# A change to a kernel

A Trainium2 kernel in raw Bass. Each change is traced through the code before it is run; then its result is given, and at the end why.

## The inputs

From the reference program:

~~~python
kernel_name = 'mk_seq_postln_d2_jaxref_r8_aa3fa8'
~~~

The reference program's inputs, by name, type and shape:

~~~text
L0_attn_x: float32 [4, 512, 128]
L0_attn_W_dkv: float32 [128, 32]
L0_attn_W_uk: float32 [32, 512]
L0_attn_W_uv: float32 [32, 512]
L0_attn_W_dq: float32 [128, 64]
L0_attn_W_uq: float32 [64, 512]
L0_attn_W_qr: float32 [64, 256]
L0_attn_W_kr: float32 [128, 32]
L0_attn_W_out: float32 [512, 128]
L0_attn_idx_wq: float32 [128, 256]
L0_attn_idx_wk: float32 [128, 64]
L0_attn_idx_w: float32 [4]
L0_attn_raw_delta: float32 [16]
L0_ffn_input_ids: int32 [2, 64]
L0_ffn_gate_w: float32 [16, 128]
L0_ffn_gate_b: float32 [16]
L0_ffn_w13: float32 [16, 128, 128]
L0_ffn_w2: float32 [16, 128, 64]
L0_ffn_w13_s: float32 [128, 128]
L0_ffn_w2_s: float32 [128, 64]
L1_attn_in_proj_w: float32 [512, 128]
L1_attn_conv_w: float32 [256, 1, 4]
L1_attn_conv_b: float32 [256]
L1_attn_x_proj_w: float32 [40, 256]
L1_attn_dt_proj_w: float32 [256, 8]
L1_attn_dt_proj_b: float32 [256]
L1_attn_A_log: float32 [256, 16]
L1_attn_D: float32 [256]
L1_attn_out_proj_w: float32 [128, 256]
L1_ffn_wg: float32 [128, 8]
L1_ffn_W: float32 [8, 128, 128]
L1_ffn_b: float32 [8, 128]
~~~

## The kernel

This version passes the check below. Parts that the changes do not touch are left out, as marked.

~~~python
from contextlib import ExitStack, contextmanager
import numpy as np
import concourse.bass as bass
from concourse import mybir
F32 = mybir.dt.float32
F16 = mybir.dt.float16
BF16 = mybir.dt.bfloat16
U32 = mybir.dt.uint32
ALU = mybir.AluOpType
ACT = mybir.ActivationFunctionType
AX = mybir.AxisListType
B, L, D = 4, 512, 128
P = 128
NT = L // P
NH, DH, DR, DC, DQ = 8, 64, 32, 32, 64
# ... lines 16 to 19 left out
NCOL = P // 4
# ... lines 21 to 33 left out
    def __init__(self, sem, per, unit=1, first=0):
        self.sem, self.per, self.unit, self.first, self.k = sem, per, unit, first, 0
    def up(self):
        self.k = self.k % self.per + 1
        return self.unit
    def now(self, b):
        return self.at(b, self.k)
    def at(self, b, k):
        row, ahead = b if isinstance(b, tuple) else (b, 0)
        return row * (self.per * self.unit) + (self.first + k + ahead * self.per) * self.unit
# ... lines 44 to 49 left out
def build(nc, x, w128, w64, consts, setup_c, out, at128, at64, atc, ats):
    with ExitStack() as ctx:
# ... lines 52 to 60 left out
        bank = [ctx.enter_context(nc.psum_tensor(f"bank{n}", [P, 512], F32)) for n in range(8)]
# ... lines 62 to 67 left out
        def piece(t, table, name):
            off, rows, shape = table[name]
            ap = t[0:rows, off:off + int(np.prod(shape))]
# ... lines 71 to 94 left out
        one = sb("one", [P, 1])
        two = sb("two", [P, 1])
# ... lines 97 to 127 left out
        QT = sb("QT", [P, 3, NCOL, NH])
        QBD = sb("QBD", [P, 3, NCOL, 4, NH])
# ... lines 130 to 138 left out
        PL = relu_s[:, 0:2, :].rearrange("p a (b c) -> p (a b) c", b=2)
# ... lines 140 to 170 left out
        SZ = sb("SZ", [P, 2, L])
        CV = sb("CV", [P, 2, L])
        U = sb("U", [P, 2, L])
# ... lines 174 to 195 left out
        GU_turn = (U[:, 0, :], U[:, 1, :], SZ[:, 0, :])
# ... lines 197 to 211 left out
        x_copied = signal("x_copied", 1)
# ... lines 213 to 251 left out
        sr_ps = signal("picked_scores_in_psum", NT)
        sr_d = signal("picked_scores_shifted", NT)
        pr_ok = signal("picked_probs_ready", NT)
        qt_ok = signal("query_columns_ready", NT)
        qbd_ok = signal("query_columns_spread", NT)
# ... lines 257 to 292 left out
        gm_ok = signal("gate_clamped", 9)
        gx_ok = signal("gate_in_sbuf", 9)
        ga_used = signal("gate_times_up_ready", 9)
        sg_ok = signal("gate_sigmoid_ready", 9)
        hu_ok = signal("hidden_ready", 9)
# ... lines 298 to 314 left out
        c_in = [signal(f"c_row_in_slot_{k}", DS // ROWS_AHEAD, 16) for k in range(ROWS_AHEAD)]
        dA_ok = signal("decay_ready", 2 * DS)
        dBu_ok = signal("drive_ready", DS)
        scan_ok = signal("states_ready", DS)
        hC_ok = signal("readout_ready", DS)
        ysum = signal("readout_summed", 2 * DS)
        yg_ok = signal("gated_ready", 1)
        op_ps = signal("scan_out_in_psum", 1)
        pm_ok = signal("gate_shifted", 1)
        pe_ok = signal("gate_exp_ready", 1)
        mk_ok = signal("choice_ready", 1)
        loc_ps = signal("slots_in_psum", 1)
        gate_ok = signal("gates_ready", 1)
        gT_ps = signal("gates_t_in_psum", 1)
        gT_sb = signal("gates_t_in_sbuf", 1)
        bias_ps = signal("bias_in_psum", 1)
        e_ps = signal("top1_out_in_psum", 2 * NT)
        e_used = signal("top1_out_used", 2 * NT)
        def weave(first, second):
            step = 0
            live = [first, second]
            while live:
                for g in list(live):
                    for _ in range(2 if g is second and step in TWICE else 1):
                        if g in live and next(g, "end") == "end":
                            live.remove(g)
                step += 1
        def both(first, second):
            while True:
                ended = [next(g, "end") == "end" for g in (first, second)]
                if all(ended):
                    return
                yield
        def turns(alone):
            return 3 if alone else 1
        first_bank = (5, 0, 2)
        def row_after(b):
# ... lines 352 to 357 stand in the diff
                for _ in range(NT * TILE_PHASES - 1):
                    next(tile_phases)
                    yield
                def row_end():
                    yield from tile_phases
                    yield from merges(b)
                yield from (row_end() if last else both(row_end(), keys(row_after(b))))
            weave(keys(0), iter(()))
            weave(attention(0), iter(()))
            close(0)
            for b in range(1, B - 1):
                weave(attention(b), rest(b - 1))
                close(b)
            weave(attention(B - 1, last=True), rest(B - 2))
            close(B - 1)
            weave(rest(B - 1, alone=True), iter(()))
        block = ctx.enter_context(nc.Block())
        @block.sync
        def _(sp):
            def load(b):
                sp.dma_start(X[:, :, :], x[b].rearrange("(n p) d -> p n d", p=P)).then_inc(x_in.sem, x_in.up())
            def keys(b):
                for _ in range(KEY_PHASES):
                    yield
            def tiles(b, last=False):
                if not last:
                    sp.wait_ge(x_copied.sem, x_copied.at(b, 1))
                    sp.sem_inc(hold_sp, 1)
                    load(b + 1)
                for i in range(NT):
                    for _ in range(3):
                        yield
                    sp.wait_ge(idx_ok.sem, idx_ok.at(b, i + 1))
                    sp.dma_start(idx_rows[i % 2].rearrange("(q j) -> q j", j=NREM), idxh[:, :]).then_inc(idx_st.sem, idx_st.up())
                    sp.wait_ge(idx_st.sem, idx_st.at(b, i + 1))
                    of_chunk = idx_rows[i % 2].rearrange("(b c x) -> c b x", b=4, c=4)
                    for c in range(4):
                        sp.dma_start(ib[:, c, :].rearrange("p (b x) -> p b x", b=4),
                                     of_chunk[c].unsqueeze(0).to_broadcast([P, 4, 2 * P])).then_inc(ib_in[c].sem, ib_in[c].up())
                    for _ in range(TILE_PHASES - 4):
# ... lines 398 to 403 left out
                    for a in range(4):
                        for bb in range(4):
                            p0 = 32 * a + 8 * bb
                            sp.dma_start(to[a, bb], RO[p0:p0 + 8, :, :]).then_inc(ro_st.sem, ro_st.up())
# ... lines 408 to 412 left out
            def merges(b):
                for _ in range(MERGE_PHASES):
                    yield
            def rest(b, alone=False):
                sp.wait_ge(rest_done.sem, rest_done.at(b, 0))
                for _ in range(ROUTE_PHASES):
# ... lines 419 to 425 left out
                for _ in range(EXPERT_PHASES - 2 + NORM_PHASES + SCAN_IN_PHASES - 4):
# ... lines 427 to 430 left out
                for n in range(DS):
                    if n == ROWS_AHEAD:
                        for _ in range(6):
# ... lines 434 to 443 left out
                for _ in range(ROWS_AHEAD + SCAN_OUT_PHASES + NORM_PHASES + TOP1_PHASES - 1):
# ... lines 445 to 460 left out
        def _(pe):
# ... lines 462 to 508 left out
            def tiles(b):
                for i in range(NT):
# ... lines 511 to 602 left out
                    def pick(c):
# ... lines 604 to 608 left out
                        for kt in range(i + 1):
                            n = round_of(i, c, kt)
                            pe.wait_ge(oh_ok.sem, oh_ok.at(b, n + 1))
                            for kind in range(2):
                                for part in range(3):
                                    for bb in range(4):
                                        m = mm(bank[2 + c % 2][32 * bb:32 * bb + 32, 256 * kind:256 * kind + 256],
                                               tparts[:, kt, part, 32 * kind:32 * kind + 32],
                                               onehot[:, n % 4, 256 * bb:256 * bb + 256],
# ... lines 618 to 637 left out
                    pe.wait_ge(qbd_ok.sem, qbd_ok.at(b, i + 1))
# ... lines 639 to 641 left out
                    for t in range(NCOL):
                        xx, a = t // 4, t % 4
                        for kind in range(3):
                            m = mm(bank[0][32 * a:32 * a + 32, 32 * xx:32 * xx + 32],
                                   QBD[:, kind, t, :, :].rearrange("p b h -> p (b h)"), GT[:, kind, t, :],
                                   start=(kind == 0), stop=(kind == 2))
                    m.then_inc(sr_ps.sem, sr_ps.up())
# ... lines 649 to 653 left out
                    for xx in range(8):
                        for bb in range(4):
                            m = mm(bank[0][32 * bb:32 * bb + 32, 256 + 32 * xx:288 + 32 * xx], PR[:, xx, :], of_bb[:, bb, :, :],
# ... lines 657 to 683 left out
            def rest(b, alone=False):
# ... lines 685 to 692 left out
                T, lag = turns(alone), 1 + alone
                def second(k):
                    pe.wait_ge(hu_ok.sem, hu_ok.at(b, k + 1))
# ... lines 696 to 702 left out
                for k in range(9):
                    if k >= T:
                        pe.wait_ge(ga_used.sem, ga_used.at(b, k - T + 1))
                    rows = P if k >= 1 else 64
                    k0 = first_bank[k % T]
                    wg = w("w1g")[:, k - 1, :] if k >= 1 else w("w1sg")
                    wu = w("w1u")[:, k - 1, :] if k >= 1 else w("w1su")
                    mm(bank[k0][0:rows, :], wg, XRT[:, :], start=True, stop=True).then_inc(ga_ps.sem, ga_ps.up())
                    mm(bank[k0 + 1][0:rows, :], wu, XRT[:, :], start=True, stop=True).then_inc(up_ps.sem, up_ps.up())
# ... lines 712 to 736 left out
                for _ in range(3):
# ... lines 738 to 749 left out
                for _ in range(5):
# ... lines 751 to 810 left out
                for _ in range(4):
# ... lines 812 to 829 left out
        def _(act):
# ... lines 831 to 837 left out
            def keys(b):
                act.wait_ge(xt_ps.sem, xt_ps.at(b, 1))
                A(XT[:, :], bank[0][:, :], ACT.Copy).then_inc(xt_sb.sem, xt_sb.up())
                yield
                for k, dst in enumerate((KI[:, :], QI[:, 0, :], QI[:, 1, :], CQ[:, :])):
                    act.wait_ge(proj_ps.sem, proj_ps.at(b, k + 1))
                    src = bank[1][0:64, :] if k == 3 else bank[1 + k][:, :]
                    A(dst, src, ACT.Copy).then_inc(proj_sb.sem, proj_sb.up())
# ... lines 846 to 851 left out
                A(KT[:, :], bank[1][:, :], ACT.Copy).then_inc(kt_sb.sem, kt_sb.up())
                yield
            def tiles(b):
                for i in range(NT):
# ... lines 856 to 872 left out
                    A(QAB[:, :, :, 0, :], bank[0][:, 256:512].rearrange("p (h c) -> p h c", h=NH).unsqueeze(1).to_broadcast([P, 2, NH, 32]),
                      ACT.Copy).then_inc(ql_ok.sem, ql_ok.up())
                    act.wait_ge(qa_ok.sem, qa_ok.at(b, i + 1))
                    A(QS[:, :, 0:HALF], QA[:, :, 1, HALF:DR], ACT.Copy)
                    A(QS[:, :, HALF:DR], QA[:, :, 1, 0:HALF], ACT.Copy, scale=-1.0).then_inc(qs_ok.sem, qs_ok.up())
# ... lines 878 to 882 left out
                    A(QBT[:, :, :].rearrange("p a c -> p (a c)"), bank[2][:, :], ACT.Copy).then_inc(qT_sb.sem, qT_sb.up())
                    if i == 0:
                        act.wait_ge(qT_ps.sem, qT_ps.at(b, 2))
                        A(QAT[:, :, :].rearrange("p a c -> p (a c)"), bank[3][:, :], ACT.Copy).then_inc(qT_sb.sem, qT_sb.up())
# ... lines 887 to 889 left out
                        if g == 1:
                            act.wait_ge(pt_ps.sem, pt_ps.at(b, 2 * i + 1))
                        for hh in range(4):
                            h = 4 * g + hh
                            sc = bank[2 + hh % 2][:, 256 * (hh // 2) + c0:256 * (hh // 2) + 224]
                            m = A(PL[:, hh, c0:224], sc, ACT.Exp, scale=SCALE, bias=nml[:, h:h + 1],
                                  accum_out=ll[:, h:h + 1])
                        m.then_inc(pl_ok.sem, pl_ok.up())
                    def local_out_t(g):
                        act.wait_ge(lt_ps.sem, lt_ps.at(b, 2 * i + g + 1))
                        if i >= 1:
                            act.wait_ge(ol_ps.sem, ol_ps.at(b, 2 * i + g - 1))
                        A(OLT[:, g, :], bank[4][:, 256 + P * g:256 + P * (g + 1)], ACT.Copy).then_inc(lt_sb.sem, lt_sb.up())
                    def local_keys(g):
                        act.wait_ge(pt_ps.sem, pt_ps.at(b, 2 * i + g + 1))
                        if g == 0 and i >= 1:
                            act.wait_ge(lt_ps.sem, lt_ps.at(b, 2 * i))
                        if g == 1:
                            act.wait_ge(lt_ps.sem, lt_ps.at(b, 2 * i + 1))
                        A(PLT1[0:W0, :, :].rearrange("p a c -> p (a c)"), bank[0][0:W0, :], ACT.Copy)
                        A(PLT2[:, :, :].rearrange("p a c -> p (a c)"), bank[1][:, :], ACT.Copy).then_inc(pt_sb.sem, pt_sb.up())
                    local_probs(0)
                    yield
                    if i >= 1:
                        act.wait_ge(oT_ps.sem, oT_ps.at(b, i))
                        A(OT[:, :, :].rearrange("p a c -> p (a c)"), bank[4][:, 256:512], ACT.Copy).then_inc(oT_sb.sem, oT_sb.up())
                    local_keys(0)
                    local_probs(1)
                    yield
                    local_out_t(0)
                    local_keys(1)
                    yield
                    def spread_query():
                        act.wait_ge(qt_ok.sem, qt_ok.at(b, i + 1))
                        if i >= 1:
                            act.wait_ge(sr_ps.sem, sr_ps.at(b, i))
                        for bb in range(4):
# ... lines 927 to 933 stand in the diff
                    yield
                    for c in range(4):
                        if c == 1 and i < NT - 1:
                            for h in range(2, 4):
                                index_relu(i + 1, h, h - 2)
                        act.wait_ge(oh_used.sem, oh_used.at(b, round_of(i, c + 1, 0)))
                        if i >= 1 and c == 0:
                            act.wait_ge(sr_ps.sem, sr_ps.at(b, i))
                        A(GT[:, 0, 8 * c:8 * c + 8, :].rearrange("p t j -> p (t j)"), bank[2 + c % 2][:, 0:256], ACT.Copy).then_inc(g_sb.sem, g_sb.up())
                        yield
                    yield
                    act.wait_ge(sr_d.sem, sr_d.at(b, i + 1))
                    A(PR[:, :, :], SRd[:, :, :], ACT.Exp, scale=SCALE).then_inc(pr_ok.sem, pr_ok.up())
                    yield
                    act.wait_ge(pbd_ps.sem, pbd_ps.at(b, i + 1))
                    for bb in range(4):
                        m = A(PBD[32 * bb:32 * bb + 32, :, :, bb, :],
                              bank[0][32 * bb:32 * bb + 32, 256:512].rearrange("p (x a h) -> p x a h", x=8, a=4), ACT.Copy)
                    m.then_inc(pbd_ok.sem, pbd_ok.up())
                    act.wait_ge(ro_ps.sem, ro_ps.at(b, i + 1))
                    if i >= 1:
                        act.wait_ge(ro_st.sem, ro_st.at(b, 16 * i))
                    else:
                        act.wait_ge(attn_done.sem, attn_done.at(b, 0))
                    A(RO[:, :, 0:DC], bank[1][:, 0:256].rearrange("p (x c) -> p x c", x=8), ACT.Copy).then_inc(ro_sb.sem, ro_sb.up())
                    yield
            def merges(b):
                yield
                act.wait_ge(dm_ok.sem, dm_ok.at(b, NT))
                A(em[:, :, :], dm[:, :, :], ACT.Exp, scale=SCALE).then_inc(em_ok.sem, em_ok.up())
                yield
                act.wait_ge(oT_ps.sem, oT_ps.at(b, NT))
                A(OT[:, :, :].rearrange("p a c -> p (a c)"), bank[4][:, 256:512], ACT.Copy).then_inc(oT_sb.sem, oT_sb.up())
                yield
            def norm_scale(b, k):
                act.wait_ge(var_ok.sem, var_ok.at(b, k))
                A(lnv[:, :], mv[:, :, 1], ACT.Ln, bias=eps[:, :]).then_inc(act2.sem, act2.up())
                act.wait_ge(act2.sem, act2.at(b, act2.k))
                A(rstd[:, :], lnv[:, :], ACT.Exp, scale=-0.5).then_inc(rstd_ok.sem, rstd_ok.up())
            def close(b):
                norm_scale(b, 1)
            def rest(b, alone=False):
                def clamped(src, dst, done):
                    low = floor[:, :][0:dst.shape[0], :]
                    A(dst, src, ACT.Relu, bias=low).then_inc(done.sem, done.up())
                def sigmoid_logs(dst):
                    low = floor[:, :][0:dst.shape[0], :]
                    A(dst, dst, ACT.Exp, scale=-1.0, bias=low).then_inc(act2.sem, act2.up())
                    act.wait_ge(act2.sem, act2.now(b))
                    A(dst, dst, ACT.Ln, bias=one[:, :][0:dst.shape[0], :]).then_inc(act2.sem, act2.up())
                    act.wait_ge(act2.sem, act2.now(b))
                def sigmoid(src, logs, dst, done):
                    clamped(src, logs, act2)
                    act.wait_ge(act2.sem, act2.now(b))
                    sigmoid_logs(logs)
                    A(dst, logs, ACT.Exp, scale=-1.0).then_inc(done.sem, done.up())
                act.wait_ge(rest_done.sem, rest_done.at(b, 0))
                act.wait_ge(rT_ps.sem, rT_ps.at(b, 1))
                A(XRT[:, :], bank[5][:, :], ACT.Copy).then_inc(rT_sb.sem, rT_sb.up())
                act.wait_ge(rl_ps.sem, rl_ps.at(b, 1))
                A(rt[:, 0, :, :], bank[7][:, 0:NT * NE].rearrange("p (n e) -> p n e", n=NT), ACT.Exp, scale=-1.0).then_inc(rl_e.sem, rl_e.up())
                yield
                T = turns(alone)
                for k in range(9):
                    rows = P if k >= 1 else 64
                    SGk, k0 = SG_turn[k % T], first_bank[k % T]
                    act.wait_ge(ga_ps.sem, ga_ps.at(b, k + 1))
# ... lines 1001 to 1009 stand in the diff
                    if k == 0:
                        act.wait_ge(comb_ok.sem, comb_ok.at(b, 1))
                    if k >= T:
                        act.wait_ge(hu_ok.sem, hu_ok.at(b, k - T + 1))
                    A(SGk[0:rows, 1, :], SGk[0:rows, 0, :], ACT.Exp, scale=-1.0).then_inc(sg_ok.sem, sg_ok.up())
                    if k == 0:
                        act.wait_ge(ct_ps.sem, ct_ps.at(b, 1))
                        A(CT[:, :], bank[7][0:NE, :], ACT.Copy).then_inc(ct_sb.sem, ct_sb.up())
                    yield
                yield
                norm_scale(b, 2)
                yield
                act.wait_ge(rT_ps.sem, rT_ps.at(b, 2))
                A(XRT[:, :], bank[5][:, :], ACT.Copy).then_inc(rT_sb.sem, rT_sb.up())
                yield
                for k in range(2):
                    act.wait_ge(xz_ps.sem, xz_ps.at(b, k + 1))
                    A(XP[:, k, DCONV - 1:], bank[5 + k][:, :], ACT.Copy).then_inc(xz_sb.sem, xz_sb.up())
                yield
                for k in range(2):
                    act.wait_ge(xz_ps.sem, xz_ps.at(b, k + 3))
                    sigmoid(bank[5 + k][:, :], ez[:, k, :], SZ[:, k, :], ze_ok)
                yield
                for j in range(2):
                    act.wait_ge(cv_ok.sem, cv_ok.at(b, j + 1))
                    sigmoid(CV[:, j, :], eu[:, j, :], U[:, j, :], ue_ok)
                yield
                yield
                act.wait_ge(xd_ps.sem, xd_ps.at(b, 1))
                A(XD[:, :], bank[7][0:40, :], ACT.Copy).then_inc(xd_sb.sem, xd_sb.up())
                yield
                yield
                for j in range(2):
                    act.wait_ge(dt_ps.sem, dt_ps.at(b, j + 1))
                    m = A(dt_x[:, j, :], bank[5 + j][:, :], ACT.Identity, bias=dtb2[:, j:j + 1])
                m.then_inc(dtx_ok.sem, dtx_ok.up())
                act.wait_ge(dtx_ok.sem, dtx_ok.now(b))
# ... lines 1047 to 1057 left out
                for n in range(DS):
                    for j in range(2):
                        if n >= 2:
                            act.wait_ge(scan_ok.sem, scan_ok.at(b, n - 1))
                        decay = bank[2 * (n % 2) + j][:, :] if alone else dA[:, n % 2, j, :]
# ... lines 1063 to 1065 left out
                for _ in range(4):
# ... lines 1067 to 1069 left out
                act.wait_ge(rT_ps.sem, rT_ps.at(b, 3))
                A(XRT[:, :], bank[5][:, :], ACT.Copy).then_inc(rT_sb.sem, rT_sb.up())
                yield
                act.wait_ge(pm_ok.sem, pm_ok.at(b, 1))
                A(pr[:, 1, :, :], pr[:, 0, :, :], ACT.Exp).then_inc(pe_ok.sem, pe_ok.up())
                yield
                yield
                act.wait_ge(gT_ps.sem, gT_ps.at(b, 1))
                A(GTs[:, :], bank[7][0:NE2, :], ACT.Copy).then_inc(gT_sb.sem, gT_sb.up())
                yield
                yield
                for i in range(NT):
                    if i == NT - 1:
                        norm_scale(b, 4)
                    yield
                yield
            first_keys = keys(0)
            next(first_keys)
            act.wait_ge(s_load, 48)
            A(dl[:, 0, :], w("rawd"), ACT.Exp, scale=-1.0).then_inc(s_seta, 1)
            A(Aneg[:, :, :].rearrange("p a c -> p (a c)"), w("alog").rearrange("p a c -> p (a c)"),
              ACT.Exp).then_inc(s_seta, 1)
            act.wait_ge(set_v.sem, SET_SIN)
            A(dl[:, 4, :], dl[:, 3, :], ACT.Sin)
            A(dl[:, 5, :], dl[:, 3, :], ACT.Sin, scale=0.5).then_inc(s_seta, 1)
            act.preload_act_table_set("natural_log_exp_and_others")
            next(first_keys)
            act.wait_ge(set_v.sem, SET_VEC)
            rows_loop(first_of(keys, first_keys), tiles, merges, close, rest)
        @block.gpsimd
        def _(pool):
            def keys(b):
                for _ in range(KEY_PHASES):
                    yield
            def tiles(b):
                pool.wait_ge(attn_done.sem, attn_done.at(b, 0))
                pool.wait_ge(x_in.sem, x_in.at(b, 1))
                pool.wait_ge(xt_ps.sem, xt_ps.at(b, 1))
                pool.sem_inc(hold_pool, 1)
                pool.tensor_copy(Y1[:, :, :], X[:, :, :]).then_inc(x_copied.sem, x_copied.up())
                for _ in range(NT * TILE_PHASES):
                    yield
            def merges(b):
                for _ in range(MERGE_PHASES):
                    yield
            def close(b):
                pass
            def rest(b, alone=False):
                pool.wait_ge(rest_done.sem, rest_done.at(b, 0))
                for _ in range(ROUTE_PHASES + 2):
                    yield
                for k in range(1, 9):
                    pool.wait_ge(ga_used.sem, ga_used.at(b, k + 1))
                    pool.wait_ge(cb_sb.sem, cb_sb.at(b, 2))
                    GUk = GU_turn[k % 3]
                    pool.tensor_tensor(GUk, GUk, CB[:, k - 1, :], ALU.mult).then_inc(ht_ok.sem, ht_ok.up())
                    yield
                    yield
                for _ in range(EXPERT_PHASES - 18 + NORM_PHASES + SCAN_IN_PHASES):
                    yield
                for n in range(DS):
                    if alone:
                        pool.wait_ge(del_ok.sem, del_ok.at(b, 1))
                        row_in = b_in[n % ROWS_AHEAD]
                        pool.wait_ge(row_in.sem, row_in.at(b, n // ROWS_AHEAD + 1))
                        if n >= 2:
                            pool.wait_ge(scan_ok.sem, scan_ok.at(b, n - 1))
                        pool.tensor_tensor(dBu[:, n % 2, :, :], DU[:, :, :], BC[:, n % ROWS_AHEAD, 0:1, :].to_broadcast([P, 2, L]),
                                           ALU.mult).then_inc(dBu_ok.sem, dBu_ok.up())
                    yield
                for _ in range(SCAN_OUT_PHASES + NORM_PHASES + TOP1_PHASES):
                    yield
            pool.wait_ge(set_v.sem, SET_VEC)
            pool.wait_ge(s_seta, 3)
            rows_loop(keys, tiles, merges, close, rest)
        @block.vector
        def _(dve):
            TT, TS, STT, CP = dve.tensor_tensor, dve.tensor_scalar, dve.scalar_tensor_tensor, dve.tensor_copy
            def keys(b):
                yield
                yield
                yield
# ... lines 1152 to 1157 left out
                CP(table[:, :, 0:DC], kv[:, :, 0:DC])
                CP(prev_c[:, :, :], bank[0][0:64, 288:384].rearrange("p (n c) -> p n c", n=3))
                for k in range(2):
                    CP(KD[:, :, k, 0:DC], kv[:, :, 0:DC])
# ... lines 1162 to 1175 left out
            def split_table(b):
                dve.wait_ge(kv_in.sem, kv_in.at(b, 1))
                CP(tparts[:, :, 0, :], table[:, :, :]).then_inc(parts_k.sem, parts_k.up())
# ... lines 1179 to 1181 left out
                CP(tparts[:, :, 1, :], tres[:, 0, :, :]).then_inc(parts_k.sem, parts_k.up())
# ... lines 1183 to 1185 left out
                CP(tparts[:, :, 2, :], tres[:, 1, :, :]).then_inc(parts_ok.sem, parts_ok.up())
# ... lines 1187 to 1216 left out
            def tiles(b):
# ... lines 1218 to 1252 left out
                for i in range(NT):
# ... lines 1254 to 1258 left out
                        top8(0, 0)
                        top8(0, 1)
                    top8(i, 2)
                    yield
                    dve.wait_ge(q_sp.sem, q_sp.at(b, i + 1))
                    if i >= 1:
                        dve.wait_ge(pbd_ps.sem, pbd_ps.at(b, i))
                    STT(out=muq[:, :, :].rearrange("p h c -> p (h c)"), in0=bank[0][:, 0:256], scalar=0.0,
                             in1=q_e[:, 2, :], op0=ALU.max, op1=ALU.add).then_inc(mu_ok.sem, mu_ok.up())
                    dve.wait_ge(mu_ok.sem, mu_ok.now(b))
                    rotate(QA[:, :, 1, :], muq[:, :, :], NH, trig[:, 0, i, :], trig[:, 1, i, :], qr_c[:, :, :], qr_s[:, :, :], qa_ok)
                    rotate(QB[:, :, 1, :], muq[:, :, :], NH, trig[:, 0, 4 + i, :], trig[:, 1, 4 + i, :], qr_c[:, :, :], qr_s[:, :, :], q_rows)
                    yield
                    def local_max(g):
                        dve.wait_ge(sl_ps.sem, sl_ps.at(b, 2 * i + g + 1))
                        for k in range(2):
                            m = dve.tensor_reduce(ml[:, 4 * g + k:4 * g + k + 3:2],
                                                  bank[2 + k][:, :].rearrange("p (h c) -> p h c", h=2)[:, :, c0:224],
                                                  AX.X, ALU.max)
                        m.then_inc(vec.sem, vec.up())
                        dve.wait_ge(vec.sem, vec.now(b))
                        TS(nml[:, 4 * g:4 * g + 4], ml[:, 4 * g:4 * g + 4], -SCALE, None, ALU.mult).then_inc(ml_ok.sem, ml_ok.up())
                    if i >= 1:
                        merge_a(b, i - 1)
                    top8(i, 3)
                    CP(idxh[:, :], idx[:, :]).then_inc(idx_ok.sem, idx_ok.up())
                    if i >= 1:
                        merge_b(b, i - 1)
                    yield
                    local_max(0)
                    yield
                    local_max(1)
                    if i >= 1:
                        merge_c(b, i - 1)
                    yield
                    yield
                    if i >= 1:
                        dve.wait_ge(qbd_ok.sem, qbd_ok.at(b, i))
# ... lines 1297 to 1302 stand in the diff
                        for kt in range(i + 1):
                            n = round_of(i, c, kt)
                            if n >= 4:
                                dve.wait_ge(oh_used.sem, oh_used.at(b, n - 3))
                            TS(onehot[:, n % 4, :], ib[:, c, :], co("pos")[:, kt:kt + 1], None, ALU.is_equal).then_inc(oh_ok.sem, oh_ok.up())
                    def turned(c):
                        dve.wait_ge(g_sb.sem, g_sb.at(b, 4 * i + c + 1))
                        if c == 0 and i >= 1:
                            dve.wait_ge(ro_ps.sem, ro_ps.at(b, i))
                        picked = bank[2 + c % 2][:, :].rearrange("p (k t j) -> p k t j", k=2, t=8)
                        TT(GT[:, 1:3, 8 * c:8 * c + 8, :], picked[:, 1:2, :, :].to_broadcast([P, 2, 8, 32]),
                           rank_turn[:, :, :].unsqueeze(2).to_broadcast([P, 2, 8, 32]), ALU.mult)
                        dve.transpose(G[:, 8 * c:8 * c + 8, :], picked[:, 0, :, :]).then_inc(gt_ok.sem, gt_ok.up())
                    for c in range(4):
                        onehots(c)
                        if c >= 1:
                            turned(c - 1)
                        yield
                    turned(3)
                    if i < NT - 1:
                        index_sum(i + 1)
                    yield
                    dve.wait_ge(sr_ps.sem, sr_ps.at(b, i + 1))
                    sp_ = bank[0][:, 0:256].rearrange("p (x j) -> p x j", x=8)
                    if i == 0:
                        TT(SR[:, :, :], sp_, co("rmask"), ALU.add).then_inc(vec.sem, vec.up())
                        dve.wait_ge(vec.sem, vec.now(b))
                        sp_ = SR[:, :, :]
                    else:
                        dve.wait_ge(ro_st.sem, ro_st.at(b, 16 * i))
                    dve.tensor_reduce(RO[:, :, 32], sp_, AX.X, ALU.max).then_inc(vec.sem, vec.up())
                    dve.wait_ge(vec.sem, vec.now(b))
                    TT(SRd[:, :, :], sp_, RO[:, :, 32:33].to_broadcast([P, 8, 32]), ALU.subtract).then_inc(sr_d.sem, sr_d.up())
                    if i < NT - 1:
                        top8(i + 1, 0)
                    dve.wait_ge(sr_d.sem, sr_d.now(b))
                    yield
                    dve.wait_ge(pr_ok.sem, pr_ok.at(b, i + 1))
# ... lines 1341 to 1375 left out
            def rest(b, alone=False):
# ... lines 1377 to 1394 left out
                m.then_inc(vec2.sem, vec2.up())
                dve.wait_ge(vec2.sem, vec2.now(b))
                CP(rif[:, :, :], ri[:, :, :]).then_inc(vec2.sem, vec2.up())
                dve.wait_ge(vec2.sem, vec2.now(b))
                for i in range(NT):
                    m = TT(req[:, i, :, :], co("iota")[:, 0:NE].unsqueeze(2).to_broadcast([P, NE, TOP_E]),
                           rif[:, i, 0:TOP_E].unsqueeze(1).to_broadcast([P, NE, TOP_E]), ALU.is_equal)
                m.then_inc(vec2.sem, vec2.up())
                dve.wait_ge(vec2.sem, vec2.now(b))
                dve.tensor_reduce(rt[:, 4, :, :], req[:, :, :, :], AX.X, ALU.add).then_inc(vec2.sem, vec2.up())
                dve.wait_ge(vec2.sem, vec2.now(b))
                TT(rt[:, 4, :, :], rt[:, 4, :, :], rt[:, 2, :, :], ALU.mult).then_inc(vec2.sem, vec2.up())
                dve.wait_ge(vec2.sem, vec2.now(b))
                dve.tensor_reduce(rs[:, 0, :], rt[:, 4, :, :], AX.X, ALU.add).then_inc(vec2.sem, vec2.up())
                dve.wait_ge(vec2.sem, vec2.now(b))
                dve.reciprocal(rs[:, 1, :], rs[:, 0, :]).then_inc(vec2.sem, vec2.up())
                dve.wait_ge(vec2.sem, vec2.now(b))
                STT(out=rt[:, 5, :, :], in0=rt[:, 4, :, :], scalar=ROUTE,
                         in1=rs[:, 1, :].unsqueeze(2).to_broadcast([P, NT, NE]), op0=ALU.mult, op1=ALU.mult).then_inc(comb_ok.sem, comb_ok.up())
                dve.wait_ge(comb_ok.sem, comb_ok.now(b))
                yield
                T, lag = turns(alone), 1 + alone
                def hidden(k):
                    rows = P if k >= 1 else 64
                    dve.wait_ge(sg_ok.sem, sg_ok.at(b, k + 1))
                    if k >= 1:
                        dve.wait_ge(ht_ok.sem, ht_ok.at(b, k))
                    else:
                        dve.wait_ge(ct_ps.sem, ct_ps.at(b, 1))
                        dve.wait_ge(ga_used.sem, ga_used.at(b, 1))
                    if k >= T:
                        dve.wait_ge(y_part.sem, y_part.at(b, k - T + 1))
                    TT(HT_turn[k % T][0:rows, :], SG_turn[k % T][0:rows, 1, :], GU_turn[k % 3][0:rows, :],
                       ALU.mult).then_inc(hu_ok.sem, hu_ok.up())
                for k in range(9):
                    rows, k0 = P if k >= 1 else 64, first_bank[k % T]
                    if k >= lag:
# ... lines 1432 to 1437 stand in the diff
                    yield
                for k in range(9 - lag, 9):
                    hidden(k)
                yield
                dve.wait_ge(y_part.sem, y_part.at(b, 9))
                TT(Y2[:, :, :], bank[7][:, :].rearrange("p (n d) -> p n d", n=NT), XR[:, :, :], ALU.add).then_inc(vec2.sem, vec2.up())
                dve.wait_ge(vec2.sem, vec2.now(b))
                norm_sums(b, Y2)
                yield
                norm_rows(b, Y2, 2, XR, ln_ok)
                yield
                yield
                dve.wait_ge(out_stored.sem, out_stored.at(b, 0))
                for j in range(2):
                    dve.wait_ge(xz_sb.sem, xz_sb.at(b, j + 1))
                    cw = w("cw")[:, j, :]
                    TS(CV[:, j, :], XP[:, j, 0:L], cw[:, 0:1], w("cb")[:, j:j + 1], ALU.mult, ALU.add).then_inc(vec2.sem, vec2.up())
                    dve.wait_ge(vec2.sem, vec2.now(b))
                    for k in range(1, DCONV):
                        done = cv_ok if k == DCONV - 1 else vec2
                        STT(out=CV[:, j, :], in0=XP[:, j, k:k + L], scalar=cw[:, k:k + 1], in1=CV[:, j, :],
                                 op0=ALU.mult, op1=ALU.add).then_inc(done.sem, done.up())
                        dve.wait_ge(done.sem, done.now(b))
                yield
                for j in range(2):
                    dve.wait_ge(ze_ok.sem, ze_ok.at(b, j + 1))
                    TT(SZ[:, j, :], SZ[:, j, :], bank[5 + j][:, :], ALU.mult).then_inc(sz_ok.sem, sz_ok.up())
                yield
                for j in range(2):
                    dve.wait_ge(ue_ok.sem, ue_ok.at(b, j + 1))
                    TT(U[:, j, :], U[:, j, :], CV[:, j, :], ALU.mult).then_inc(u_ok.sem, u_ok.up())
                    dve.wait_ge(u_ok.sem, u_ok.now(b))
                for _ in range(3):
                    yield
                yield
                dve.wait_ge(dt_sp.sem, dt_sp.at(b, 1))
                TT(dt_a, dt_b, dt_c, ALU.mult).then_inc(vec2.sem, vec2.up())
# ... lines 1475 to 1495 left out
                if not alone:
                    drive(0)
                yield
                for n in range(DS):
                    dve.wait_ge(dA_ok.sem, dA_ok.at(b, 2 * n + 2))
                    dve.wait_ge(dBu_ok.sem, dBu_ok.at(b, n + 1))
                    for j in range(2):
                        state = last_states[j][:, :] if alone else hs[:, j, :]
                        decay = bank[2 * (n % 2) + j][:, :] if alone else dA[:, n % 2, j, :]
                        m = dve.tensor_tensor_scan(state, decay, dBu[:, n % 2, j, :], 0.0, ALU.mult, ALU.add)
                    m.then_inc(scan_ok.sem, scan_ok.up())
                    if n < DS - 1 and not alone:
# ... lines 1508 to 1513 left out
                    if alone:
# ... lines 1515 to 1562 left out
                CP(rif[:, :, :], ri[:, :, :]).then_inc(vec2.sem, vec2.up())
# ... lines 1564 to 1567 left out
                CP(mk_bf[:, :, :], mk[:, :, :]).then_inc(mk_ok.sem, mk_ok.up())
# ... lines 1569 to 1582 left out
                CP(cum_bf[:, :], cum[:, :]).then_inc(vec2.sem, vec2.up())
# ... lines 1584 to 1602 left out
            for t in (QBD[:, :, :, :, :], PBD[:, :, :, :, :], XP[:, :, :]):
# ... lines 1604 to 1613 left out
            CP(ident_bf[:, :], ident)
            CP(tri_bf[:, :], once("tri"))
            CP(lmask_bf[:, :, :], once("lmask"))
            TS(dtb2[:, :], w("dtb"), 2.0, None, ALU.mult)
            CP(WQ[:, 0, :], wh("qr"))
# ... lines 1619 to 1627 left out
            TS(dl[:, 3, :], dl[:, 3, :], 3.1415925, -3.1415925, ALU.min, ALU.max).then_inc(set_v.sem, set_v.up())
            dve.wait_ge(set_v.sem, set_v.k)
            assert set_v.k == SET_SIN
            dve.wait_ge(s_setp, 2)
            CP(WQ[:, 1, :], bank[4][0:64, 0:256])
            CP(WVO[:, :, :].rearrange("p a c -> p (a c)"), bank[5][:, 0:256])
            dve.wait_ge(s_seta, 3)
            TT(dl[:, 6, :], dl[:, 5, :], dl[:, 5, :], ALU.mult).then_inc(set_v.sem, set_v.up())
            dve.wait_ge(set_v.sem, set_v.k)
            TS(dl[:, 6, :], dl[:, 6, :], 2.0, -1.0, ALU.mult, ALU.add)
            TS(dl[:, 7, :], dl[:, 4, :], -1.0, None, ALU.mult).then_inc(set_v.sem, set_v.up())
            dve.wait_ge(set_v.sem, set_v.k)
            cd = dl[:, 6, :].unsqueeze(1).to_broadcast([P, 9, HALF])
            sd = dl[:, 7, :].unsqueeze(1).to_broadcast([P, 9, HALF])
            trig_t = Y1[:, :, :].rearrange("p n d -> p (n d)")[:, 0:18 * HALF].rearrange("p (s a c) -> p s a c", s=2, a=9)
            TT(trig[:, 0, :, :], once("cosb"), cd, ALU.mult)
            TT(trig_t[:, 0, :, :], once("sinb"), sd, ALU.mult)
            TT(trig[:, 1, :, :], once("sinb"), cd, ALU.mult)
            TT(trig_t[:, 1, :, :], once("cosb"), sd, ALU.mult).then_inc(set_v.sem, set_v.up())
            dve.wait_ge(set_v.sem, set_v.k)
            TT(trig[:, 0, :, :], trig[:, 0, :, :], trig_t[:, 0, :, :], ALU.subtract)
            TT(trig[:, 1, :, :], trig[:, 1, :, :], trig_t[:, 1, :, :], ALU.add).then_inc(set_v.sem, set_v.up())
            dve.wait_ge(set_v.sem, set_v.k)
            rank_trig = SR[:, 0:2, :].rearrange("p s (k c) -> p s k c", k=2)
            for k in range(2):
                m = CP(rank_trig[:, :, k, :], trig[:, :, 8, :])
            m.then_inc(set_v.sem, set_v.up())
            dve.wait_ge(set_v.sem, set_v.k)
            dve.transpose(rank_turn[:, :, :], SR[:, 0:2, :]).then_inc(set_v.sem, set_v.up())
            dve.wait_ge(set_v.sem, set_v.k)
            assert set_v.k == SET_VEC
            dve.sem_inc(attn_done.sem, 1)
            dve.sem_inc(rest_done.sem, 1)
            rows_loop(keys, tiles, merges, close, rest)
        for name, s in signals.items():
            assert s.k == s.per, f"{name} rises {s.k} times in a batch row, not {s.per}"
PER = {"vec": 81, "vec2": 70, "vec_k": 2, "act": 8, "act2": 37, "act_k": 2}
SET_SIN = 5
SET_VEC = 11
KEY_PHASES, TILE_PHASES, MERGE_PHASES = 4, 14, 3
ROUTE_PHASES, EXPERT_PHASES, NORM_PHASES, SCAN_IN_PHASES, SCAN_OUT_PHASES, TOP1_PHASES = 2, 18, 2, 10, 3, 8
TWICE = (33, 39, 56)
TOP1_BANKS = ((5, 6), (2, 3), (5, 6), (7, 5))
def pack(pieces, rows):
    where, cols, off = {}, [], 0
    for name, a in pieces.items():
        a = np.asarray(a)
        where[name] = (off, a.shape[0], a.shape[1:])
        flat = a.reshape(a.shape[0], -1)
        if a.shape[0] < rows:
            flat = np.concatenate([flat, np.zeros((rows - a.shape[0], flat.shape[1]), flat.dtype)], 0)
        cols.append(flat)
        off += flat.shape[1]
    return np.ascontiguousarray(np.concatenate(cols, 1)), where
def constants():
    p = np.arange(P)[:, None]
    c = np.arange(P)[None, :]
    theta = (1.0 / np.float32(10000.0) ** (2.0 * np.arange(HALF, dtype=np.float32) / DR)).astype(np.float32)
    pos = np.zeros((P, 9), np.float32)
    for i in range(NT):
        pos[:, i] = P * i + np.arange(P)
        pos[:, 4 + i] = 2 * (P * i + np.arange(P)) - (LW - 1)
    pos[:, 8] = LW + np.arange(P) % 32
    ang = (pos[:, :, None] * theta[None, None, :]).astype(np.float32).astype(np.float64)
    lm = np.full((P, 2, 224), NEG, np.float32)
    a96, s128 = np.arange(96)[None, :], np.arange(P)[None, :]
    lm[:, 0, 0:96][(p < 64) | ((p <= TOPK - 2) & (a96 > p))] = 0
    lm[:, 0, 96:224][(p >= 64) & (s128 <= p) & (s128 >= p - (LW - 1))] = 0
    w192 = np.arange(192)[None, :] - 64
    lm[:, 1, 32:224][(w192 <= p) & (w192 >= p - (LW - 1))] = 0
    a, bb, xx, j = (np.arange(P) // 32)[:, None, None], (np.arange(P) // 8 % 4)[:, None, None], \
        np.arange(8)[None, :, None], np.arange(32)[None, None, :]
    t = 32 * bb + 4 * xx + a
    f = np.float32
    return {
        "ident": np.eye(P, dtype=f), "tri": (p < c).astype(f), "lmask": lm,
        "top0": np.where(c[:, 0:64] <= p - 64, 0, NEG_TOP).astype(f), "top1": np.where(c <= p, 0, NEG_TOP).astype(f),
        "rmask": np.where(j <= t - LW, 0, NEG).astype(f),
        "cosb": np.cos(ang).astype(f), "sinb": np.sin(ang).astype(f),
        "pos": (p + P * np.arange(NT)[None, :]).astype(f), "iota": np.broadcast_to(np.arange(NE), (P, NE)).astype(f),
    }
def kernel(**inputs):
# ... lines 1710 to 1715 left out
    rows = lambda v: np.broadcast_to(v[None, :], (P, v.shape[0]))
    w13 = f("w13").transpose(2, 0, 1)
    w128, at128 = pack({
        "wk2": np.concatenate([g("idx_wk"), g("idx_wk")], 1), "wq": g("idx_wq"), "dq": g("W_dq"),
        "kv": np.concatenate([g("W_dkv"), g("W_kr")], 1), "idxw": rows(g("idx_w")), "rawd": rows(g("raw_delta")),
        "alog": m("A_log").reshape(2, P, DS).transpose(1, 0, 2), "dtb": m("dt_proj_b").reshape(2, P).T,
        "gate": f("gate_w").T, "gb": rows(f("gate_b")),
# ... lines 1723 to 1748 left out
~~~

## The check

Each version is built for the chip and then run in the instruction-level simulator with its race detector on. The run must end, and the outputs must be finite and agree with the reference within bounds. A version can fail by a data race, a semaphore race, a deadlock, NaN or inf, wrong values, a read of memory that it has not written, or a refusal by the build. The simulator fills memory that was never written with NaN and refuses most reads of bytes that still belong to an earlier tile.

## Change 1, to the kernel above

~~~diff
--- before.py
+++ after.py
@@ -352,6 +352,8 @@
             return (b, 1)
         def first_of(keys, begun):
             return lambda b: begun if isinstance(b, int) and b == 0 else keys(b)
+        def spread_by_dve(b, i):
+            return i < 2 or b == 0
         def rows_loop(keys, tiles, merges, close, rest):
             def attention(b, last=False):
                 tile_phases = tiles(b)
@@ -927,7 +929,8 @@
                             m = A(QBD[32 * bb:32 * bb + 32, :, :, bb, :], QT[32 * bb:32 * bb + 32, :, :, :], ACT.Copy)
                         m.then_inc(qbd_ok.sem, qbd_ok.up())
                     local_out_t(1)
-                    spread_query()
+                    if not spread_by_dve(b, i):
+                        spread_query()
                     if i < NT - 1:
                         for h in range(2):
                             index_relu(i + 1, h, h)
@@ -1001,9 +1004,10 @@
                     if k >= T:
                         act.wait_ge(sg_ok.sem, sg_ok.at(b, k - T + 1))
                     clamped(bank[k0][0:rows, :], SGk[0:rows, 0, :], gm_ok)
-                    if k >= 3:
-                        act.wait_ge(hu_ok.sem, hu_ok.at(b, k - 2))
-                    A(GU_turn[k % 3][0:rows, :], bank[k0][0:rows, :], ACT.Copy).then_inc(gx_ok.sem, gx_ok.up())
+                    if not alone:
+                        if k >= 3:
+                            act.wait_ge(hu_ok.sem, hu_ok.at(b, k - 2))
+                        A(GU_turn[k % 3][0:rows, :], bank[k0][0:rows, :], ACT.Copy).then_inc(gx_ok.sem, gx_ok.up())
                     yield
                     act.wait_ge(gm_ok.sem, gm_ok.at(b, k + 1))
                     sigmoid_logs(SGk[0:rows, 0, :])
@@ -1297,6 +1301,13 @@
                     dve.wait_ge(qs_ok.sem, qs_ok.at(b, i + 1))
                     dve.transpose(QT[:, 0:2, :, :].rearrange("p k t h -> p h k t"), QA[:, :, :, :])
                     dve.transpose(QT[:, 2, :, :].rearrange("p t h -> p h t"), QS[:, :, :]).then_inc(qt_ok.sem, qt_ok.up())
+                    if spread_by_dve(b, i):
+                        dve.wait_ge(qt_ok.sem, qt_ok.at(b, i + 1))
+                        if i >= 1:
+                            dve.wait_ge(sr_ps.sem, sr_ps.at(b, i))
+                        for bb in range(4):
+                            m = CP(QBD[32 * bb:32 * bb + 32, :, :, bb, :], QT[32 * bb:32 * bb + 32, :, :, :])
+                        m.then_inc(qbd_ok.sem, qbd_ok.up())
                     yield
                     def onehots(c):
                         dve.wait_ge(ib_in[c].sem, ib_in[c].at(b, i + 1))
@@ -1432,6 +1443,11 @@
                         hidden(k - lag)
                     if k >= 1:
                         yield
+                    if alone:
+                        dve.wait_ge(gm_ok.sem, gm_ok.at(b, k + 1))
+                        if k >= 3:
+                            dve.wait_ge(hu_ok.sem, hu_ok.at(b, k - 2))
+                        CP(GU_turn[k % 3][0:rows, :], bank[k0][0:rows, :]).then_inc(gx_ok.sem, gx_ok.up())
                     dve.wait_ge(gx_ok.sem, gx_ok.at(b, k + 1))
                     dve.wait_ge(up_ps.sem, up_ps.at(b, k + 1))
                     TT(GU_turn[k % 3][0:rows, :], GU_turn[k % 3][0:rows, :], bank[k0 + 1][0:rows, :], ALU.mult).then_inc(ga_used.sem, ga_used.up())
~~~

### Trace

**Step 1: the hunks in order.**
- Hunk 1 adds `spread_by_dve(b, i)`, true for i < 2 or b == 0.
- Hunk 2 makes ACT's `spread_query()` conditional. It drops ACT's waits on `qt_ok` and `sr_ps`, its reads of `QT`, its writes of `QBD` and its `qbd_ok` rise in those tiles.
- Hunk 3 skips ACT's copy `bank[k0]` -> `GU_turn[k % 3]`, its `hu_ok` wait and the `gx_ok` rise when `alone`.
- Hunk 4 adds the same spread on DVE after the `QT` transposes.
- Hunk 5 adds the gate copy on DVE when `alone`, behind `gm_ok` and `hu_ok`.

**Step 2: which tiles, and the builder's counts.** B = 4, NT = 4. DVE spreads (0,0..3), (1..3,0) and (1..3,1), which is 10 rises. ACT spreads tiles 2 and 3 of rows 1..3, which is 6. The total is 16, and `self.k % self.per + 1` after 16 ups with per 4 ends at 4. `gx_ok` rises 27 times on ACT (rows 0..2) and 9 on DVE (row 3), 36 in all, so k ends at 9. The assert `s.k == s.per` holds for both. Every printed wait on these two uses `at(b, n)`, not `now`, so splitting the builder's counter over two engines does not shift a threshold. `tiles` is reached with Python ints from `attention(0)`, `range(1, B - 1)` and `B - 1`, so `b == 0` evaluates the same way on both engines.

**Step 3: shapes and legality of the spread.** `QBD[32bb:32bb+32, :, :, bb, :]` is [32, 3, 32, 8], and so is `QT[32bb:32bb+32]`. Starts are 0, 32, 64, 96 on both sides, with one SBUF input each, so the two-SBUF-inputs hang condition on VectorE has no new first member. The dtype is the same on each side. The operands are legal.

**Step 4: does DVE read `QT` before the transposes land?** The Trainium skill's VectorE page warns that the pipeline drain does not protect a same-engine read after write. Here `dve.wait_ge(qt_ok.sem, qt_ok.at(b, i + 1))` sits between them. The second transpose carries the rise and the first stands ahead of it in the strict FIFO queue. The read is fenced.

**Step 5: can a `QBD` write overtake PE's reads of the previous tile?** For i = 1 there is `dve.wait_ge(sr_ps.sem, sr_ps.at(b, 1))`, and `sr_ps` rises on PE's last score matmul. For i = 0 of row b >= 1 there is no explicit wait, but DVE had already executed `wait_ge(sr_ps.sem, sr_ps.at(b-1, 4))` in tile 3. For i = 0 of row 0 the only earlier write is setup's fill over `QBD`, on DVE itself, followed by the `set_v` waits. WAW against ACT: ACT's write at (1,3) precedes `qbd_ok` 8, which PE waits for before the matmuls raising `sr_ps` 8, which DVE awaited. In the other direction, ACT's (1,2) write waits for `qt_ok.at(1, 3)` and `sr_ps.at(1, 2)`. Both directions are ordered.

**Step 6: can two engines' rises of `qbd_ok` swap?** Values for row 1: 5 and 6 from DVE, 7 and 8 from ACT. ACT's 7 needs `qt_ok` 7. DVE issues that transpose only after `dve.wait_ge(qbd_ok.sem, qbd_ok.at(1, 2))`, value 6. DVE's 9 in row 2 follows its wait on `sr_ps` 8, which PE raises only past `qbd_ok` 8. From 5 to 6, DVE's tile 1 waits for `qbd_ok.at(1, 1)`. Each value has exactly one rise that can make it.

**Step 7: `QT` overwrites.** At tile i >= 1 the wait `qbd_ok.at(b, i)` covers the reader, whichever engine it was. At i = 0 of a new row, the (b-1,3) read precedes `qbd_ok` 4b, and so DVE's `sr_ps` wait. At tile 3 after tile 2 of rows 1 to 3 the reader is ACT, and the wait is on its rise. Nothing is left open on `QT`.

**Step 8: what else did ACT's dropped `qt_ok` wait protect?** ACT writes `QS` and the other half of `QA` in tile i+1, while DVE's transposes of tile i read them. Is that still ordered? ACT in tile i later waits for `sr_d.at(b, i + 1)`, raised by DVE after those transposes, with DVE's own `qt_ok` wait between them in tiles where ACT lost its wait. That `sr_d` wait closes the question at i = 0, 1 and 3 alike.

**Step 9: what did the dropped `sr_ps` wait protect?** `GT` kind 0: `if i >= 1 and c == 0` keeps its own `sr_ps` wait. At i = 0 of a later row, ACT has passed `sr_d.at(b-1, 4)`, behind DVE's `sr_ps` wait. `index_relu(i + 1, h, h)` now may start earlier. `PL` aliases `relu_s[:, 0:2]`, and its PE readers are covered by `local_keys(1)`, which waits for `pt_ps.at(b, 2i + 2)`. `index_relu`'s own waits and banks are left out. DVE's printed work in that phase, the transposes and the spread, reads only SBUF, so no new DVE bank access stands there.

**Step 10: did PE or DVE lean on ACT through `qbd_ok`?** PE's score matmuls write bank 0, which ACT read in `local_keys(1)`. They use `GT`, whose DVE part follows `g_sb.at(b, 4i + c + 1)`, ACT rises later than `local_keys(1)` in ACT's order. PE's exact `gt_ok` wait falls in left-out lines (639 to 641 or nearby), but the `GT` read needed one before as well. DVE picks up ACT's progress through `qs_ok` and `g_sb`.

**Step 11: the gate copy, row 3, T = 3, lag = 2.** k = 0: bank 5, `gm_ok` 1 of the row, copy of 64 rows into `U[:, 0, :]`, then wait `gx_ok` 1, then multiply by bank 6. k = 4: `hidden(2)`, wait `gm_ok` 5, `hu_ok` 2 (`hidden(1)`, already issued), copy bank 0 into `U[:, 1, :]`. k = 8: bank 2, `hu_ok` 6 is `hidden(5)`, `SZ[:, 0, :]`. One PSUM input per instruction and an fp32 bank read by VectorE are legal.

**Step 12: bank conflict between ACT and DVE on `bank[k0]`?** The PSUM page of the Trainium skill counts even two reads of one bank and quadrant as a collision. ACT's `clamped` is the only remaining ACT read there, and it raises `gm_ok`, which DVE awaits before `CP`. PE refills bank k0 at k+3 only after `ga_used.at(b, k + 1)`, raised behind both reads. ACT's next read of it waits for that matmul's `ga_ps`. The accesses stay apart.

**Step 13: `GU_turn` reuse.** Pool's multiply of k-3 raises `ht_ok`, awaited by `hidden(k-3)`, whose `hu_ok` DVE awaits before the copy. For k < 3 the last users are row 2's scan work. ACT's `rest_done` wait and `gm_ok` put the copy after them. Row 3's `gx_ok` rises follow DVE's wait for row 2's ninth, so these two rising engines cannot mix either.

**Step 14: a cycle?** In the alone loop ACT's `clamped(k)` waits on `ga_ps` and its own `sg_ok` k-2. The preceding sigmoid k-1 needs `hu_ok` k-3, which DVE issued before. PE's k needs `ga_used` k-2, already issued. DVE's new `hu_ok` and `sr_ps` waits name rises behind it in its own queue or already awaited. No cycle forms.

**Step 15: weighing.** No fault was found. The riskiest new access is DVE's write of `QBD` beside PE's reads and ACT's writes. `sr_ps.at(b, i)`, with the previous row's final `sr_ps` wait, closes it. The remaining doubt lies in left-out lines around `index_relu` and PE's waits. The forecast is a pass.

Verdict before the run: it passes the check (chance of passing: 90 in 100).

### Result

The version passed the check.

## Why change 1 passed

A near version failed with a data race:

~~~text
RaceCondition: Serialization hazard (Pool instruction with Q7 core 2 reading SBUF partitions 32-47 then Pool instruction with Q7 core 0 reading SBUF partitions 32-47): the earlier instruction is Pool instruction #5 and engine Pool is only synchronized with Pool instructions through #4 when the current instruction issues; two Q7 cores both reading, or both writing, the same 16 SBUF partitions at the same time can corrupt data and hang the Pool engine (seen on trn2 hardware). Make the Pool engine wait for the earlier instruction's completion before it issues the current one.
Earlier instruction:
[cut]
~~~

From that version to this one (the hunks that bear on the fault; 5 others are left out):

~~~diff
--- before.py
+++ after.py
@@ -1111,16 +1112,6 @@
                 pool.sem_inc(hold_pool, 1)
                 pool.tensor_copy(Y1[:, :, :], X[:, :, :]).then_inc(x_copied.sem, x_copied.up())
-                for i in range(NT):
-                    for _ in range(QT_PHASE):
-                        yield
-                    if spread_by_pool(b, i):
-                        pool.wait_ge(qt_ok.sem, qt_ok.at(b, i + 1))
-                        if i >= 1:
-                            pool.wait_ge(sr_ps.sem, sr_ps.at(b, i))
-                        for bb in range(4):
-                            m = pool.tensor_copy(QBD[32 * bb:32 * bb + 32, :, :, bb, :], QT[32 * bb:32 * bb + 32, :, :, :])
-                        m.then_inc(qbd_ok.sem, qbd_ok.up())
-                    for _ in range(TILE_PHASES - QT_PHASE):
-                        yield
+                for _ in range(NT * TILE_PHASES):
+                    yield
             def merges(b):
                 for _ in range(MERGE_PHASES):
@@ -1311,4 +1302,11 @@
                     dve.transpose(QT[:, 0:2, :, :].rearrange("p k t h -> p h k t"), QA[:, :, :, :])
                     dve.transpose(QT[:, 2, :, :].rearrange("p t h -> p h t"), QS[:, :, :]).then_inc(qt_ok.sem, qt_ok.up())
+                    if spread_by_dve(b, i):
+                        dve.wait_ge(qt_ok.sem, qt_ok.at(b, i + 1))
+                        if i >= 1:
+                            dve.wait_ge(sr_ps.sem, sr_ps.at(b, i))
+                        for bb in range(4):
+                            m = CP(QBD[32 * bb:32 * bb + 32, :, :, bb, :], QT[32 * bb:32 * bb + 32, :, :, :])
+                        m.then_inc(qbd_ok.sem, qbd_ok.up())
                     yield
                     def onehots(c):
~~~

The weak place is the query spread, four copies that start at partitions 0, 32, 64 and 96. The near version issued them as `pool.tensor_copy(QBD[32 * bb:32 * bb + 32, :, :, bb, :], ...)`.

By the message, Q7 core 2 read partitions 32-47 in Pool instruction #5, and core 0 then read the same partitions with Pool synchronised only through #4. Cores are counted from the operand's start. Core 2 on 32-47 therefore means a wide operand starting at 0, likely `pool.tensor_copy(Y1[:, :, :], X[:, :, :])`. Core 0 on 32-47 means a start at 32, likely the bb = 1 copy. The printed waits on `qt_ok` and `sr_ps` name other engines' rises, and here neither covered Pool's own earlier instruction.

Here the spread is `m = CP(QBD[32 * bb:32 * bb + 32, ...)` on VectorE, which has no Q7 cores. Pool's printed compute operands all start at 0 and span 128 partitions, so each core keeps its own 16.

The new place holds by its waits: `qt_ok.at(b, i + 1)` before `QT` is read, `sr_ps.at(b, i)` before `QBD` is overwritten, and `qbd_ok.at(b, i)` before the next transposes. The same-core-partitions rule comes from the message; the need for a same-engine wait on VectorE comes from a skill page.

On a chip. No chip run of this version is shown, and a pass in the simulator leaves that open.

The trace in hindsight. Steps 4 to 6 decided it: transpose to copy, copy against the matmuls, and the order of `qbd_ok` rises all recount correctly.

Step 13 is false at one trip: "Pool's multiply of k-3 raises `ht_ok`". At k = 3 there is no such multiply, since Pool runs `range(1, 9)`; `hidden(0)` waits for `ga_used` 1 instead, and the buffer is still protected.

Step 8's list, "i = 0, 1 and 3", omits tile 2 of row 0, where ACT also lost its wait; ACT's `sr_d` wait covers it. Step 14 does not name the new `gm_ok` wait.

Steps 9 and 10 rested on left-out lines (`index_relu`, PE's `gt_ok` wait), and step 5 on the left-out body of the fill. The pass settles these doubts for the simulator only.

To carry over. When copies that start at partitions 32, 64 or 96 are placed on an engine, check whether it is Pool: there they need a wait or an explicit drain behind Pool's own earlier instructions that read the partitions the copies read, or write those they write, through another core, while on VectorE the check is the waits: before the copy reads its source, before it overwrites its destination and before the source is rewritten.
